# A change to a kernel

A Trainium2 kernel in raw Bass. Each change is traced through the code before it is run; then its result is given, and at the end why.

## The inputs

From the reference program:

~~~python
kernel_name = 'mk_seq_preln_d2_jaxref_r8_522aa0'
~~~

The reference program's inputs, by name, type and shape:

~~~text
L0_attn_encodings: float32 [32, 256, 128]
L0_attn_attn_W: float32 [128, 384]
L0_attn_attn_b: float32 [384]
L0_attn_out_W: float32 [128, 128]
L0_attn_out_b: float32 [128]
L0_ffn_gate: float32 [128, 8]
L0_ffn_W1: float32 [8, 128, 256]
L0_ffn_b1: float32 [8, 256]
L0_ffn_W2: float32 [8, 256, 128]
L0_ffn_b2: float32 [8, 128]
L1_attn_qkv_w: float32 [128, 384]
L1_attn_qkv_b: float32 [384]
L1_attn_out_w: float32 [128, 128]
L1_attn_out_b: float32 [128]
L1_ffn_gate_kernel: float32 [128, 8]
L1_ffn_w0_kernel: float32 [8, 128, 256]
L1_ffn_w1_kernel: float32 [8, 128, 256]
L1_ffn_wo_kernel: float32 [8, 256, 128]
~~~

## The kernel

This version passes the check below. Parts that the changes do not touch are left out, as marked.

~~~python
from contextlib import ExitStack
import concourse.bass as bass
from concourse import mybir
ALU = mybir.AluOpType
ACT = mybir.ActivationFunctionType
AX = mybir.AxisListType
F32 = mybir.dt.float32
F32R = mybir.dt.float32r
BF16 = mybir.dt.bfloat16
U32 = mybir.dt.uint32
I32 = mybir.dt.int32
P = 128
D = 128
SEQ = 256
TILES = SEQ // P
HEADS = 16
HD = D // HEADS
GROUPS = 4
SLOTS = HEADS // GROUPS
EXPERTS = 8
HID = 256
CHUNKS = HID // P
# ... lines 23 to 27 left out
RING = 3
VG, VC = 137, 32
VW = GROUPS * VG
ATTN_SLOTS = 12
UNITS = 3 * GROUPS
# ... lines 33 to 43 stand in the diff
        self.past = least >= count
        self.least = min(least, count - 1) if loop is None else least
        self.number = self.least if loop is None else loop * unroll + least
        self.ring = self.least % RING
        self.turn = self.least // RING if loop is None else loop * (unroll // RING) + least // RING
# ... lines 49 to 59 stand in the diff
        for u in range(unroll):
            for slot in range(slots):
                work(lambda back, u=u: Batch(first + u - back, loop, count, unroll), slot)
    for i in range(count, count + deepest):
        for slot in range(slots):
            work(lambda back, i=i: Batch(i - back, None, count, unroll), slot)
            if also:
# ... lines 67 to 82 stand in the diff
    with ExitStack() as ctx:
        def sb(name, shape, dt=F32):
            return ctx.enter_context(nc.sbuf_tensor(name, shape, dt))
        def sem(name):
            return ctx.enter_context(nc.semaphore(name))
        X = sb("X", [P, BATCHES * TILES, D])
# ... lines 89 to 93 left out
        xn = sb("xn", [P, TILES, D])
# ... lines 95 to 114 left out
        ident = sb("ident", [P, P])
# ... lines 116 to 120 left out
        raw_up = sb("raw_up", [P, EXPERTS, HID])
# ... lines 122 to 131 left out
        x_row = sb("x_row", [P, RING, PICKS, TILES, ROW])
# ... lines 133 to 137 left out
        lane = sb("lane", [P, EXPERTS])
        hot = sb("hot", [P, PICKS, TILES, EXPERTS], BF16)
        taken = sb("taken", [P, RING, 3, EXPERTS], BF16)
        place = sb("place", [P, PICKS, TILES, EXPERTS])
        expert_rows = sb("expert_rows", [P, TILES, EXPERTS], BF16)
        row_at = sb("row_at", [P, RING, PICKS, TILES], U32)
        odds = sb("odds", [P, TILES, 2])
        both_odds = sb("both_odds", [P, TILES])
        before_b = sb("before_b", [P, P], BF16)
# ... lines 147 to 157 stand in the diff
        s_flat = up_part[:, :, :].rearrange("p e h -> p (e h)")
        z_flat = kz[:, :, :, :].rearrange("p a b c -> p (a b c)")
        p_flat = probs[:, :, :, :].rearrange("p a b c -> p (a b c)")
        d_flat = w_down[:, :, :, :].rearrange("p e c d -> p (e c d)")
        b_up_flat = b_up[:, :, :].rearrange("p e c -> p (e c)")
        def region(at, *shape):
            n = 1
            for a in shape:
                n *= a
            names = "abc"[:len(shape)]
            return p_flat[:, at:at + n].rearrange("p (" + " ".join(names) + ") -> p " + " ".join(names), **{k: a for k, a in zip(names, shape)})
        xs = region(0, UNROLL, TILES, ROW)
# ... lines 170 to 187 stand in the diff
            return up_flat(k, part)[:, e * HID:(e + 1) * HID]
        def up_raw(k, e):
# ... lines 190 to 196 stand in the diff
            t2_ps o_t_ok y_ps x_ok u_ps c_ok cu_ok os_ok b_ok st_ok ag_ok nm_ok rd_ok""".split()
        S = {n: sem("a_" + n) for n in names + ["r_ok"]}
        rnames = """shift_ok xn_ok t_ps rt_ok lg_ps lg_ok top_ok pick_ok pick_f_ok hot_ok taken_ok next_ok
            odds_ok sum_ok id_ok g_ok tail_ok pos_ps place_ok row_ok""".split()
        R = {n: sem("r_" + n) for n in rnames}
        fnames = "t_ps xh_ok xl_ok up_ps silu_ok h_ok ht_ps ht_ok y_ps raw_ok y_ok".split()
        F = {n: sem("f_" + n) for n in fnames}
        rows_sent = [sem(f"rows_sent{r}") for r in range(RING)]
        written = [sem(f"written{r}") for r in range(RING)]
# ... lines 206 to 212 stand in the diff
        x_first, x_rest = sem("x_first"), sem("x_rest")
        w_attn = [sem("w_attn0"), sem("w_attn1")]
        w_raw_in = [sem("w_raw_in0"), sem("w_raw_in1")]
        w_gate_in, w_ffn_in, w_split = sem("w_gate_in"), sem("w_ffn_in"), sem("w_split")
        up_in, up2_in, up_hi, up_split = sem("up_in"), sem("up2_in"), sem("up_hi"), sem("up_split")
        masks_ok, consts_dve, kz_ok = sem("masks_ok"), sem("consts_dve"), sem("kz_ok")
        kz_zero, causal_ok, no_floor = sem("kz_zero"), sem("causal_ok"), sem("no_floor")
        b_v_wide, b_v_ps, b_out_ok = sem("b_v_wide"), sem("b_v_ps"), sem("b_out_ok")
# ... lines 221 to 224 left out
        def after(eng, s, b, per, count, base):
            if b.exists:
                eng.wait_ge(s, b.number * per + (base * per + count))
            elif b.past:
                eng.wait_ge(s, b.number * per + (base * per + per))
# ... lines 230 to 233 left out
        def after_norms(eng, s, first, second, layer):
            done = layer * (BATCHES + LAG) + 1
# ... lines 236 to 239 left out
            else:
                eng.wait_ge(s, first.number + done)
# ... lines 242 to 245 left out
        def v_view(r, kt, n):
            return v_pad[:, r, kt, :].rearrange("p (g x) -> p g x", g=GROUPS)[:, :, 0:SLOTS * VC]\
# ... lines 248 to 264 stand in the diff
        def _(sp):
            sp.dma_start(X[:, 0:FIRST * TILES, :], x_view[:, 0:FIRST * TILES, :]).then_inc(x_first, 16)
            for layer in range(2):
# ... lines 268 to 271 left out
                sp.dma_start(b_out[:, layer, :], w["out_b"][layer].partition_broadcast(P)).then_inc(w_attn[layer], 16)
            sp.dma_start(X[:, FIRST * TILES:, :], x_view[:, FIRST * TILES:, :]).then_inc(x_rest, 16)
# ... lines 274 to 278 left out
            def load_down(layer):
                sp.dma_start(w_down[:, :, :, :], w["down"][layer].rearrange("e (c p) d -> p e c d", p=P)).then_inc(w_ffn_in, 16)
# ... lines 281 to 286 stand in the diff
            for layer in range(2):
                base = layer * BATCHES
                def step(at, slot):
                    b = at(0)
                    if layer and b.exists:
                        if b.least == 0:
                            for r in range(RING):
                                sp.wait_ge(written[r], 32 * (GRANULES // RING))
# ... lines 295 to 317 left out
                                  .then_inc(stacks_in[b.ring], 16)
                pipeline(sp, BATCHES, 4 + layer, 1, step)
# ... lines 320 to 341 stand in the diff
                            after(sp, F["t_ps"], back, 1, 1, layer * GRANULES)
                            sp.sem_inc(sp_passed)
                        base_row = sp.value_load(tables[0:1, 0, bass.ds(b.number, 1)], min_val=0, max_val=SPILL)
# ... lines 345 to 351 stand in the diff
            for r in range(RING):
                sp.wait_ge(written[r], 2 * 32 * (GRANULES // RING))
            sp.wait_ge(F["y_ps"], 2 * GRANULES)
            sp.wait_ge(F["y_ok"], 2 * GRANULES)
# ... lines 356 to 365 left out
        def _(pool):
            done = [0]
# ... lines 368 to 378 left out
            nc.gpsimd.affine_select(out=one_rows[:, :], in_=one_rows[:, :], compare_op=ALU.is_ge, fill=0.0,
                                    base=97, pattern=[[2, HEADS]], channel_multiplier=-1).then_inc(masks_ok, 1)
            link(nc.gpsimd.memset(mask, 0.0))
            nc.gpsimd.affine_select(out=mask, in_=mask, compare_op=ALU.is_ge, fill=NEG,
                                    base=0, pattern=[[-1, P]], channel_multiplier=1).then_inc(masks_ok, 1)
            link(nc.gpsimd.memset(later[:, :, :], 1.0))
            nc.gpsimd.memset(ones_b[:, :], 1.0)
            nc.gpsimd.affine_select(out=before_b[:, :], in_=later[:, 1, :], compare_op=ALU.is_gt, fill=0.0,
# ... lines 387 to 393 stand in the diff
            link(nc.gpsimd.memset(spare[:, :, :], 0.0))
            nc.gpsimd.memset(spare[:, :, D + 1:D + 2], 1.0).then_inc(spare_ok, 1)
            nc.gpsimd.affine_select(out=later[:, 0, :], in_=later[:, 0, :], compare_op=ALU.is_gt, fill=0.0,
                                    base=0, pattern=[[-1, P]], channel_multiplier=1).then_inc(masks_ok, 1)
            nc.gpsimd.memset(neg_max[:, :, 0, 1:3, :], FLOOR)
            link(nc.gpsimd.memset(neg_max[:, :, 1, 2, :], FLOOR))
# ... lines 400 to 406 stand in the diff
            ins.then_inc(kz_zero, 1)
            pool.wait_ge(masks_ok, 3)
            nc.gpsimd.tensor_copy(mask_b[:, :], mask)
            nc.gpsimd.tensor_copy(ident_b[:, :], ident[:, :]).then_inc(causal_ok, 1)
            def parts(layer):
# ... lines 412 to 428 left out
                def row_ids(b):
                    after(pool, R["xn_ok"], b, 1, 1, base)
# ... lines 431 to 439 stand in the diff
                        after(pool, R["row_ok"], b, 1, 1, base)
# ... lines 441 to 444 left out
                    nc.gpsimd.indirect_dma_start(out=rows_dram, out_offset=bass.IndirectOffsetOnAxis(ap=row_at[:, b.ring, s, t:t + 1], axis=0),
                                                 in_=x_row[:, b.ring, s, t, :], in_offset=None).then_inc(rows_sent[b.ring], 16)
                def select_unit(b, g, kind):
# ... lines 448 to 450 left out
                    nc.gpsimd.affine_select(out=view, in_=view, compare_op=ALU.is_ge, fill=0.0, base=0,
                                            pattern=[[0, SLOTS], [1, P]], channel_multiplier=-1).then_inc(S["p_sel"], 1)
                def attention(at, slot, ahead=None):
                    b0, b2, b3, b4, b5, b6, b7 = at(0), at(2), at(3), at(4), at(5), at(6), at(7)
# ... lines 455 to 475 left out
                    if slot == 2 and b0.exists:
# ... lines 477 to 480 left out
                        nc.gpsimd.tensor_tensor(tiles(b0), tiles(b0), b_out[:, layer, :].unsqueeze(1).broadcast_to([P, TILES, D]),
                                                ALU.add).then_inc(S["b_ok"], 1)
                def feed_forward(at, slot):
                    b = at(5)
                    if b.exists:
                        after(pool, F["y_ok"], b, 1, 1, layer * GRANULES)
                        pool.sem_inc(pool_passed)
                        for t in range(TILES):
# ... lines 489 to 497 stand in the diff
            act.wait_ge(consts_dve, 1)
# ... lines 499 to 502 left out
            def norm_t_hi(b, base):
                after(act, S["t_ps"], b, 1, 1, base)
                nc.scalar.activation(xt_hi[:, b.ring, :], ps[:, BA, 0:SEQ], ACT.Copy).then_inc(S["xt_hi_ok"], 1)
            def parts(layer):
                base = layer * BATCHES
                def attention(at, slot, ahead=None):
                    b0, b1, b2, b3, b4, b5, b6 = (at(i) for i in range(7))
# ... lines 510 to 579 left out
                def feed_forward(at, slot):
                    b1, b2, b3, b4, b5 = (at(i) for i in range(1, 6))
                    if b1.exists:
                        after(act, F["t_ps"], b1, 1, 1, fbase)
                        after(act, F["up_ps"], at(4), 1, 1, fbase)
                        nc.scalar.activation(xt_hi[:, b1.ring, :], ps[:, BX, 0:SEQ], ACT.Copy).then_inc(F["xh_ok"], 1)
                    if b5.exists:
                        after(act, *((F["y_ps"] if layer else F["raw_ok"]), b5, 1, 1, 0 if layer == 0 else fbase))
                        past = at(8)
                        if past.exists:
                            act.wait_ge(written[past.ring], (granule_turn(past, layer) + 1) * 32)
# ... lines 591 to 597 stand in the diff
                        after(act, F["ht_ps"], b4, 1, 1, fbase)
                        nc.scalar.activation(h_rows[:, b2.pair, :], ps[:, BU[0][b2.pair], :], ACT.Silu).then_inc(F["silu_ok"], 1)
# ... lines 600 to 610 stand in the diff
                    if e == 0 and k == 0:
                        act.wait_ge(S["st_ps"], BATCHES * UNITS * (layer + 1))
                        act.wait_ge(up_in, 16 * (layer + 1))
# ... lines 614 to 629 stand in the diff
            for layer in range(2):
# ... lines 631 to 633 left out
                nc.tensor.matmul(ps[:, BR, layer * D:(layer + 1) * D], o_norm[:, layer, :], w_out[:, layer, :], start=True, stop=True, skip_group_check=True).then_inc(b_v_ps, 1)
            def parts(layer):
# ... lines 636 to 643 left out
                def attention(at, slot, ahead=None):
                    b0, b1, b2, b3, b4, b5, b6, b7 = (at(i) for i in range(8))
# ... lines 646 to 772 left out
                    if slot == 10 and b6.exists:
                        if b6.least == 0 and layer == 0:
                            pe.wait_ge(lanes_ok, 4)
                        after(pe, R["next_ok"], b6, 1, 1, base)
                        after(pe, S["qk_lo_ok"], b0, 1, 1, base)
# ... lines 778 to 803 stand in the diff
                        for k in range(ups):
                            for t in range(TILES):
                                for j, (a, part) in enumerate(((xt_hi, 0), (xt_lo, 0), (xt_hi, 1))):
                                    ins = nc.tensor.matmul(ps[:, BU[k][b2.pair], t * HID:(t + 1) * HID], a[:, b2.ring, t * P:(t + 1) * P], up_flat(k, part)[:, bass.ds(off, HID)],
                                                           start=(j == 0), stop=(j == 2), skip_group_check=True)
                        ins.then_inc(F["up_ps"], 1)
# ... lines 810 to 835 stand in the diff
            for r in range(RING):
                nc.vector.memset(v_pad[:, r, :, :], 0.0)
            nc.vector.memset(m_pad[:, :, :].bitcast(F32), 0.0)
# ... lines 839 to 844 stand in the diff
                for g in range(GROUPS):
# ... lines 846 to 864 left out
            def parts(layer):
# ... lines 866 to 914 left out
                        nc.vector.tensor_reduce(taken[:, (b.ring + 1) % RING, 0, :], taken[:, b.ring, :, :].rearrange("p a e -> p e a"), AX.X, ALU.add).then_inc(R["next_ok"], 1)
# ... lines 916 to 922 left out
                def attention(at, slot, ahead=None):
                    b0, b1, b2, b3, b4, b5, b6 = (at(i) for i in range(7))
# ... lines 925 to 997 left out
                    if slot == 7 and b4.exists:
                        after(dve, S["y_ps"], b4, 1, 1, base)
                        after(dve, S["b_ok"], b4, 1, 1, base)
                        nc.vector.tensor_tensor(tiles(b4), tiles(b4), ps[:, BR, SEQ:2 * SEQ].rearrange("p (t d) -> p t d", t=TILES), ALU.add).then_inc(S["x_ok"], 1)
                    if slot == 0 and b6.exists:
                        after(dve, R["lg_ps"], b6, 1, 1, base)
                        nc.vector.tensor_copy(lg[:, :, :], ps[:, BR, LG].rearrange("p (t e) -> p t e", t=TILES)).then_inc(R["lg_ok"], 1)
                    if slot == 1 and b6.exists:
                        if b6.least == 0:
# ... lines 1007 to 1015 stand in the diff
                        tail = x_row[:, b6.ring, :, :, D]
                        nc.vector.tensor_reduce(both_odds[:, :], odds[:, :, :], AX.X, ALU.add).then_inc(R["sum_ok"], 1)
                        after(dve, R["sum_ok"], b6, 1, 1, base)
                        nc.vector.reciprocal(tail[:, 0, :], both_odds[:, :]).then_inc(R["g_ok"], 1)
# ... lines 1020 to 1068 stand in the diff
                        after(dve, F["up_ps"], b4, 1, 1, fbase)
                        nc.vector.tensor_tensor(xt_lo[:, b1.ring, :], ps[:, BX, 0:SEQ], xt_hi[:, b1.ring, :].bitcast(F32), ALU.subtract).then_inc(F["xl_ok"], 1)
# ... lines 1071 to 1077 stand in the diff
                        if layer:
                            after(dve, F["silu_ok"], b2, 1, 1, 0)
                            nc.vector.tensor_tensor(h_rows[:, b2.pair, :], h_rows[:, b2.pair, :], ps[:, BU[1][b2.pair], :], ALU.mult).then_inc(F["h_ok"], 1)
                        else:
                            nc.vector.tensor_copy(h_rows[:, b2.pair, :], ps[:, BU[0][b2.pair], :]).then_inc(F["h_ok"], 1)
                return attention, prepare, table, feed_forward
            def last():
                for i in range(BATCHES // 4):
                    part = X[:, i * 4 * TILES:(i + 1) * 4 * TILES, :]
# ... lines 1087 to 1103 left out
    b0, b1 = i["L0_attn_attn_b"], i["L1_attn_qkv_b"]
# ... lines 1105 to 1125 left out
~~~

## The check

Each version is built for the chip and then run in the instruction-level simulator with its race detector on. The run must end, and the outputs must be finite and agree with the reference within bounds. A version can fail by a data race, a semaphore race, a deadlock, NaN or inf, wrong values, a read of memory that it has not written, or a refusal by the build. The simulator fills memory that was never written with NaN and refuses most reads of bytes that still belong to an earlier tile.

## Change 1, to the kernel above

~~~diff
--- before.py
+++ after.py
@@ -33,11 +33,19 @@
 PICKS = 2
 GRANULE = 256
 TOKENS = 32 * SEQ
-GRANULES = 72
+EARLY = 26
+GRANULES_A = ((EARLY * 512 + 8 * 255) // GRANULE)
+GRANULES_B = (((32 - EARLY) * 512 + 8 * 255) // GRANULE)
+GRANULES = GRANULES_A + GRANULES_B
 UNROLL = 12
-STRIDE = TOKENS + GRANULE
+STRIDE = GRANULE + TOKENS
 ROW = D + 2
 SPILL = EXPERTS * STRIDE
+TURN_AT = ({(3, 4): 0, (3, 8): 1, (4, 1): 2, (4, 4): 3, (4, 7): 4, (4, 10): 5, (5, 1): 6, (5, 4): 7, (5, 7): 8, (5, 10): 9,
+            (6, 1): 10, (6, 4): 11, (6, 7): 12, (6, 10): 13, (7, 3): 14, (7, 7): 15, (7, 10): 16},
+           {(3, 5): 0, (3, 9): 1, (4, 5): 2, (4, 9): 3, (5, 5): 4, (5, 8): 5, (5, 11): 6, (6, 1): 7, (6, 3): 8, (6, 5): 9,
+            (6, 7): 10, (6, 9): 11, (6, 11): 12, (7, 2): 13, (7, 5): 14, (7, 8): 15, (7, 11): 16})
+LAST_STATIC = 17
 class Batch:
     def __init__(self, least, loop, count, unroll=RING):
         self.exists = least >= 0 and least < count
@@ -49,11 +57,11 @@
         self.pair = self.least % 2
         self.six = self.least % UNROLL
         self.sixth = self.least // UNROLL if loop is None else loop + least // UNROLL
-def pipeline(eng, count, deepest, slots, work, also=None, unroll=RING):
+def pipeline(eng, count, deepest, slots, work, also=None, unroll=RING, done=0):
     first = deepest
     while (count - first) % unroll:
         first += 1
-    for i in range(first):
+    for i in range(done, first):
         for slot in range(slots):
             work(lambda back, i=i: Batch(i - back, None, count, unroll), slot)
     with eng.Fori(0, (count - first) // unroll) as loop:
@@ -67,16 +75,24 @@
                 also(i, slot)
 def run(eng, count, blocks, last):
     for layer, (attention, prepare, table, feed_forward) in enumerate(blocks):
+        turns = TURN_AT[layer]
         def with_attention(i, slot):
-            if i == count + 3 + layer and slot < EXPERTS:
-                prepare(0, slot)
+            step = i - count - layer
+            if step == 2 and slot >= 9:
+                for k in range(3 * (slot - 9), min(3 * (slot - 8), EXPERTS)):
+                    prepare(0, k)
+            if layer and step == 3 and slot >= 8:
+                for k in range(2 * (slot - 8), 2 * (slot - 7)):
+                    prepare(1, k)
+            table(step, slot)
+            if (step, slot) in turns:
+                feed_forward(lambda back: Batch(turns[(step, slot)] - back, None, GRANULES, UNROLL), 0)
         def shifted(at, slot):
             attention(at, slot)
         def after_combine(at, slot):
             attention(lambda back: at(back + 1), slot, at(0))
         pipeline(eng, count, 8 + layer, ATTN_SLOTS, after_combine if layer else shifted, with_attention)
-        table()
-        pipeline(eng, GRANULES, 8, 1, feed_forward, unroll=UNROLL)
+        pipeline(eng, GRANULES, 8, 1, feed_forward, unroll=UNROLL, done=len(turns))
     last()
 def build(nc, w, x_dram, out_dram):
     BATCHES = x_dram.shape[0]
@@ -147,11 +163,12 @@
         ones_b = sb("ones_b", [P, P], BF16)
         steps32 = sb("steps32", [P, 32])
         tri8 = sb("tri8", [P, EXPERTS, EXPERTS])
-        j_lane = sb("j_lane", [P, GRANULES])
+        j_lane = sb("j_lane", [P, GRANULES_A])
         spare = sb("spare", [P, PICKS, ROW])
         y_back = sb("y_back", [P, PICKS, TILES, D])
         tables = sb("tables", [P, 4, GRANULES], I32)
-        starts = sb("starts", [P, EXPERTS], I32)
+        ends = sb("ends", [P, 2, 2, EXPERTS])
+        start_e = sb("start_e", [P, EXPERTS + 1])
         mask = y_back[:, 0, 0, :]
         q_flat = q_stack[:, :, :, :].rearrange("p a b c -> p (a b c)")
         k_flat = halves[:, :, :, :].rearrange("p a b c -> p (a b c)")
@@ -170,18 +187,22 @@
         h_rows = region(3120, 2, TILES * HID)
         h_t = region(4144, 2, CHUNKS * SEQ)
         y_row = region(5168, RING, TILES, D)
-        b_down = x_row[:, :, :, :, :].rearrange("p r s t c -> p (r s t c)")[:, 0:EXPERTS * D]
+        b_down = raw_up[:, :, :].rearrange("p e h -> p (e h)")[:, 0:EXPERTS * D]
         raw_b = region(4096, EXPERTS, HID)
         back4 = [p_flat[:, a:a + 2048].rearrange("p (s t d) -> p s t d", s=PICKS, d=D) for a in (0, 2048, 4096)]
-        need_e, upto_e = (p_flat[:, a:a + EXPERTS] for a in (8, 16))
-        many_e = region(64, EXPERTS, 32)
-        sums_e = region(320, EXPERTS, EXPERTS)
-        past_j = region(384, GRANULES, EXPERTS)
-        gone_j = region(960, GRANULES, EXPERTS)
-        e_j, g_j, b_j = (p_flat[:, a:a + GRANULES] for a in (1536, 1608, 1680))
+        def table_space(part):
+            span = GRANULES_B if part else GRANULES_A
+            flat, small = y_back[:, :, :, :].rearrange("p s t d -> p (s t d)"), xn[:, :, :].rearrange("p t d -> p (t d)")
+            count_e, need_e, upto_e, delta_e = (small[:, a:a + EXPERTS] for a in (0, 8, 16, 24))
+            sums_e = small[:, 32:32 + EXPERTS * EXPERTS].rearrange("p (a b) -> p a b", a=EXPERTS)
+            e_j, b_j = (small[:, a:a + span] for a in (96, 96 + GRANULES_A))
+            many_e = flat[:, 0:EXPERTS * 32].rearrange("p (a b) -> p a b", a=EXPERTS)
+            past_j = flat[:, 0:span * EXPERTS].rearrange("p (a b) -> p a b", a=span)
+            places = (count_e, many_e, need_e, sums_e, upto_e, delta_e, past_j, past_j, e_j, b_j)
+            return places
         rows_dram = nc.dram_tensor("rows_dram", [SPILL + GRANULE, ROW], F32, kind="Internal").ap()
         back_dram = nc.dram_tensor("back_dram", [PICKS * TOKENS, D], F32, kind="Internal").ap()
-        back_view = [back_dram[s * TOKENS:(s + 1) * TOKENS, :].rearrange("(n p) d -> p n d", p=P) for s in range(PICKS)]
+        back_view = [back_dram[s * TOKENS:(s + 1) * TOKENS, :].rearrange("(p n) d -> p n d", p=P) for s in range(PICKS)]
         def up_flat(k, part):
             return ((q_flat, s_flat), (k_flat, z_flat))[k][part]
         def up_w(k, part, e):
@@ -190,7 +211,7 @@
             return (raw_b if k else raw_up)[:, e, :]
         ps = ctx.enter_context(nc.psum_tensor("ps", [P, 8, 512], F32))
         BS, BT, BO, BA, BR = (0, 1, 6), (2, 3), 4, 5, 7
-        BU, BH, BX, BY = ((2, 3), (4, 7)), (0, 1), 6, 5
+        BU, BH, BX, BY = ((2, 3), (4, 1)), 0, 6, (1, 7)
         LG, PO = slice(SEQ, SEQ + 16), slice(496, 512)
         names = """ln_mv rstd_ok xn_ok t_ps xt_hi_ok xt_lo_ok qk_ps qk_hi_ok qk_lo_ok
             v_ps v_ok s_ps s_max m_ok mt_ps m_rep st_ps p_exp p_sel pv_ok o_rows_ok ot_ps o_norm_ok
@@ -206,7 +227,7 @@
         xs_in = [sem(f"xs_in{r}") for r in range(UNROLL)]
         y_in, combined, filled, b_in = sem("y_in"), sem("combined"), sem("filled"), sem("b_in")
         count_ps, table_ok, tab, spare_ok, lanes_ok = sem("count_ps"), sem("table_ok"), sem("tab"), sem("spare_ok"), sem("lanes_ok")
-        starts_ok = sem("starts_ok")
+        taken_zero = sem("taken_zero")
         last_in = [sem(f"last_in{r}") for r in range(RING)]
         last_a, last_ok, y_first = sem("last_a"), sem("last_ok"), sem("y_first")
         stacks_in = [sem(f"stacks_in{r}") for r in range(RING)]
@@ -248,17 +269,14 @@
                 .rearrange("p g (c y) -> p g c y", c=SLOTS)[:, :, :, 0:n]
         TURNS = [(BATCHES - r + RING - 1) // RING for r in range(RING)]
         FIRST = 4
-        TAB = 13
+        TAB = 17
         LAG = 5
         def turns_before(b, layer):
             return b.turn + layer * TURNS[b.ring]
         def xs_turn(b, layer):
-            return b.sixth + layer * (GRANULES // UNROLL)
+            return b.sixth + layer * ((GRANULES - b.six + UNROLL - 1) // UNROLL)
         def granule_turn(b, layer):
             return b.turn + layer * (GRANULES // RING)
-        def fill(eng, e):
-            at = eng.value_load(starts[0:1, e:e + 1], min_val=0, max_val=SPILL)
-            eng.dma_start(rows_dram[bass.ds(at, GRANULE), :].rearrange("(p t) c -> p t c", t=TILES), spare[:, :, :]).then_inc(filled, 16)
         x_view = x_dram.rearrange("b (t p) d -> p (b t) d", p=P)
         out_view = out_dram.rearrange("b (t p) d -> p (b t) d", p=P)
         @block.sync
@@ -281,6 +299,9 @@
             sp.wait_ge(w_split, 2)
             load_up(raw_up, w["up"][0][0], up_in)
             load_down(0)
+            sp.wait_ge(spare_ok, 1)
+            for k in range(EXPERTS + 1):
+                sp.dma_start(rows_dram[k * STRIDE:k * STRIDE + GRANULE, :].rearrange("(p t) c -> p t c", t=TILES), spare[:, :, :]).then_inc(filled, 16)
             def sp_queries(b, part):
                 sp.dma_start(q_stack[32 * part:32 * part + 32, b.ring, :, :].bitcast(F32), halves[:, b.ring, 2 * (part == 1), :].bitcast(F32))\
                   .then_inc(stacks_in[b.ring], 16)
@@ -320,22 +341,21 @@
                 sp.wait_ge(S["pv_ok"], BATCHES * GROUPS * (layer + 1))
                 if layer:
                     sp.dma_start(raw_b, w["up"][1][1].rearrange("e d h -> d e h")).then_inc(up2_in, 16)
-                sp.wait_ge(starts_ok, layer + 1)
-                if layer == 0:
-                    sp.wait_ge(spare_ok, 1)
-                    sp.dma_start(rows_dram[SPILL:SPILL + GRANULE, :].rearrange("(p t) c -> p t c", t=TILES), spare[:, :, :]).then_inc(filled, 16)
-                for e in range(EXPERTS // 2):
-                    fill(sp, e)
+                sp.wait_ge(table_ok, 2 * layer + 1)
                 for r in range(RING):
-                    sp.wait_ge(rows_sent[r], 64 * TURNS[r] * (layer + 1))
-                if layer == 0:
-                    sp.dma_start(b_down, w["b2"].rearrange("e d -> (e d)").partition_broadcast(P)).then_inc(b_in, 16)
-                sp.wait_ge(table_ok, layer + 1)
-                sp.wait_ge(filled, 16 * (1 + EXPERTS * (layer + 1)))
+                    sp.wait_ge(rows_sent[r], 64 * (TURNS[r] * layer + (EARLY - r + RING - 1) // RING))
+                sp.wait_ge(filled, 16 * (1 + EXPERTS))
                 def granule(at, slot):
                     b = at(0)
                     if b.exists:
                         back = at(UNROLL)
+                        if layer == 0 and b.least == 4:
+                            sp.wait_ge(up_split, EXPERTS)
+                            sp.dma_start(b_down, w["b2"].rearrange("e d -> (e d)").partition_broadcast(P)).then_inc(b_in, 16)
+                        if b.least == LAST_STATIC:
+                            for r in range(RING):
+                                sp.wait_ge(rows_sent[r], 64 * TURNS[r] * (layer + 1))
+                            sp.wait_ge(table_ok, 2 * layer + 2)
                         if back.exists:
                             sp.wait_ge(written[back.ring], (granule_turn(back, layer) + 1) * 32)
                             sp.sem_inc(sp_passed)
@@ -345,7 +365,7 @@
                         sp.dma_start(xs[:, b.six, :, :], rows_dram[bass.ds(base_row, GRANULE), :].rearrange("(p t) c -> p t c", t=TILES)).then_inc(xs_in[b.six], 16)
                 pipeline(sp, GRANULES, UNROLL, 1, granule, unroll=UNROLL)
                 if layer == 0:
-                    sp.wait_ge(up_split, EXPERTS)
+                    sp.wait_ge(F["raw_ok"], GRANULES)
                     load_up(raw_up, w["up"][1][0], up_in)
                     sp.wait_ge(F["y_ps"], GRANULES)
                     load_down(1)
@@ -387,7 +407,7 @@
                                     base=0, pattern=[[1, P]], channel_multiplier=-1).then_inc(lanes_ok, 1)
             nc.gpsimd.iota(lane[:, :], pattern=[[1, EXPERTS]], base=0, channel_multiplier=0, allow_small_or_imprecise_dtypes=True).then_inc(lanes_ok, 1)
             nc.gpsimd.iota(steps32[:, :], pattern=[[GRANULE, 32]], base=0, channel_multiplier=0, allow_small_or_imprecise_dtypes=True)
-            nc.gpsimd.iota(j_lane[:, :], pattern=[[1, GRANULES]], base=0, channel_multiplier=0, allow_small_or_imprecise_dtypes=True)
+            nc.gpsimd.iota(j_lane[:, :], pattern=[[1, GRANULES_A]], base=0, channel_multiplier=0, allow_small_or_imprecise_dtypes=True)
             link(nc.gpsimd.memset(tri8[:, :, :], 1.0))
             nc.gpsimd.affine_select(out=tri8[:, :, :], in_=tri8[:, :, :], compare_op=ALU.is_ge, fill=0.0, base=0,
                                     pattern=[[1, EXPERTS], [-1, EXPERTS]], channel_multiplier=0).then_inc(lanes_ok, 1)
@@ -400,7 +420,7 @@
             nc.gpsimd.affine_select(out=neg_max[:, :, 1, 2, :], in_=neg_max[:, :, 1, 2, :], compare_op=ALU.not_equal, fill=3e38,
                                     base=-(P - 1), pattern=[[0, RING], [0, HEADS]], channel_multiplier=1).then_inc(masks_ok, 1)
             for e in range(EXPERTS):
-                ins = nc.gpsimd.memset(expert_rows[:, :, e:e + 1], float(STRIDE // P * e))
+                ins = nc.gpsimd.memset(expert_rows[:, :, e:e + 1], float(STRIDE // P * e + GRANULE // P))
             ins.then_inc(lanes_ok, 1)
             for r in range(RING):
                 ins = nc.gpsimd.memset(kz[0:96, r, :, :].bitcast(F32), 0.0)
@@ -431,9 +451,9 @@
                     pool.sem_inc(pool_passed)
                     number = x_row[:, b.ring, :, :, D + 1].bitcast(I32)
                     if b.least == 0:
-                        ins = nc.gpsimd.iota(number, pattern=[[TOKENS, PICKS], [P, TILES]], base=0, channel_multiplier=1)
+                        ins = nc.gpsimd.iota(number, pattern=[[TOKENS, PICKS], [1, TILES]], base=0, channel_multiplier=TILES * BATCHES)
                     else:
-                        ins = nc.gpsimd.tensor_scalar(number, x_row[:, (b.ring + RING - 1) % RING, :, :, D + 1].bitcast(I32), SEQ, None, ALU.add)
+                        ins = nc.gpsimd.tensor_scalar(number, x_row[:, (b.ring + RING - 1) % RING, :, :, D + 1].bitcast(I32), TILES, None, ALU.add)
                     ins.then_inc(R["id_ok"], 1)
                 def send_row(b, k):
                     if k == 0:
@@ -489,9 +509,7 @@
                             nc.gpsimd.indirect_dma_start(out=back_dram, out_offset=bass.IndirectOffsetOnAxis(ap=xs[:, b.six, t, D + 1:D + 2].bitcast(U32), axis=0),
                                                          in_=y_row[:, b.ring, t, :], in_offset=None,
                                                          bounds_check=PICKS * TOKENS - 1, oob_is_err=False).then_inc(written[b.ring], 16)
-                def table():
-                    pass
-                return attention, lambda k, e: None, table, feed_forward
+                return attention, lambda k, e: None, lambda step, slot: None, feed_forward
             run(pool, BATCHES, [parts(0), parts(1)], lambda: None)
         @block.scalar
         def _(act):
@@ -591,7 +609,7 @@
                         elif layer and b5.least < RING:
                             act.wait_ge(written[b5.ring], 32 * (GRANULES // RING))
                         for t in range(TILES):
-                            ins = nc.scalar.activation(y_row[:, b5.ring, t, :], ps[:, BY, t * D:(t + 1) * D], ACT.Copy, scale=xs[:, b5.six, t, D:D + 1])
+                            ins = nc.scalar.activation(y_row[:, b5.ring, t, :], ps[:, BY[layer], t * D:(t + 1) * D], ACT.Copy, scale=xs[:, b5.six, t, D:D + 1])
                         ins.then_inc(F["y_ok"], 1)
                     if layer and b2.exists:
                         after(act, F["up_ps"], b2, 1, 1, fbase)
@@ -600,11 +618,14 @@
                     if layer == 0 and b3.exists:
                         if b3.least == 0:
                             act.wait_ge(w_gate_in, 48)
+                            act.wait_ge(table_ok, 2 * layer + 1)
+                        if b3.least == LAST_STATIC - 3:
+                            act.wait_ge(table_ok, 2 * layer + 2)
                         at_bias = act.value_load(tables[0:1, 3, bass.ds(b3.number, 1)], min_val=0, max_val=CHUNKS * (EXPERTS - 1))
                         after(act, F["ht_ps"], b3, 1, 1, fbase)
                         after(act, F["y_ps"], b5, 1, 1, fbase)
                         for ch in range(CHUNKS):
-                            ins = nc.scalar.activation(h_t[:, b3.pair, ch * SEQ:(ch + 1) * SEQ], ps[:, BH[0], ch * SEQ:(ch + 1) * SEQ], ACT.Relu,
+                            ins = nc.scalar.activation(h_t[:, b3.pair, ch * SEQ:(ch + 1) * SEQ], ps[:, BH, ch * SEQ:(ch + 1) * SEQ], ACT.Relu,
                                                        bias=b_up_flat[:, bass.ds(at_bias + ch, 1)])
                         ins.then_inc(F["ht_ok"], 1)
                 def prepare(k, e):
@@ -614,16 +635,7 @@
                     if e == 0 and k == 1:
                         act.wait_ge(up2_in, 16)
                     nc.scalar.activation(up_w(k, 0, e), up_raw(k, e), ACT.Copy).then_inc(up_hi, 1)
-                def table():
-                    act.wait_ge(starts_ok, layer + 1)
-                    act.wait_ge(spare_ok, 1)
-                    for e in range(EXPERTS // 2, EXPERTS):
-                        fill(act, e)
-                    if layer:
-                        for e in range(EXPERTS):
-                            prepare(1, e)
-                    act.wait_ge(table_ok, layer + 1)
-                return attention, prepare, table, feed_forward
+                return attention, prepare, lambda step, slot: None, feed_forward
             run(act, BATCHES, [parts(0), parts(1)], lambda: None)
         @block.tensor
         def _(pe):
@@ -778,26 +790,27 @@
                         after(pe, S["m_rep"], b2, 1, 1, base)
                         out = ps[:, BA, PO]
                         kept = taken[:, b6.ring, :, :]
+                        if b6.least in (EARLY, BATCHES - 1):
+                            counted = taken[:, (b6.ring if b6.least == EARLY else (b6.ring + 1) % RING), 0:1, :]
+                            nc.tensor.matmul(ps[:, BA, 0:2 * EXPERTS].rearrange("p (a e) -> p a e", a=2), ones_b[:, :], counted.broadcast_to([P, 2, EXPERTS]), start=True, stop=False, skip_group_check=True)
+                            nc.tensor.matmul(ps[:, BA, EXPERTS:2 * EXPERTS], ones_b[:, :], expert_rows[:, 0, :], start=False, stop=True, skip_group_check=True).then_inc(count_ps, 1)
                         nc.tensor.matmul(out, before_b[:, :], kept[:, 1:3, :].rearrange("p a e -> p (a e)"), start=True, stop=False, skip_group_check=True)
                         nc.tensor.matmul(out, ones_b[:, :], expert_rows[:, :, :].rearrange("p t e -> p (t e)"), start=False, stop=False, skip_group_check=True)
                         nc.tensor.matmul(out, ones_b[:, :], kept[:, 0:1, :].broadcast_to([P, TILES, EXPERTS]), start=False, stop=False, skip_group_check=True)
                         nc.tensor.matmul(out[:, EXPERTS:], ones_b[:, :], kept[:, 1, :], start=False, stop=True, skip_group_check=True).then_inc(R["pos_ps"], 1)
-                def table():
-                    after_all = BATCHES * (layer + 1)
-                    pe.wait_ge(R["next_ok"], after_all)
-                    pe.wait_ge(R["place_ok"], after_all)
-                    nc.tensor.matmul(ps[:, BA, 0:EXPERTS], ones_b[:, :], taken[:, BATCHES % RING, 0, :], start=True, stop=True, skip_group_check=True).then_inc(count_ps, 1)
-                    pe.wait_ge(table_ok, layer + 1)
-                    pe.wait_ge(S["x_ok"], after_all)
-                    pe.wait_ge(R["lg_ok"], after_all)
-                    pe.wait_ge(S["s_max"], after_all * UNITS)
-                    pe.wait_ge(w_ffn_in, 16 * (layer + 1))
-                    pe.wait_ge(up_split, EXPERTS * (1 + 2 * layer))
+                after_all = BATCHES * (layer + 1)
                 ups = 1 + layer
                 fbase = layer * GRANULES
                 def feed_forward(at, slot):
                     b0, b1, b2, b3, b4, b5 = (at(i) for i in range(6))
+                    if b0.least == LAST_STATIC:
+                        pe.wait_ge(table_ok, 2 * layer + 2)
                     if b2.exists:
+                        if b2.least == 0:
+                            pe.wait_ge(table_ok, 2 * layer + 1)
+                            pe.wait_ge(S["p_exp"], after_all * UNITS)
+                            pe.wait_ge(S["o_rows_ok"], after_all)
+                            pe.wait_ge(up_split, EXPERTS * (1 + 2 * layer))
                         off = pe.value_load(tables[0:1, 1, bass.ds(b2.number, 1)], min_val=0, max_val=(EXPERTS - 1) * HID)
                         after(pe, F["xl_ok"], b2, 1, 1, fbase)
                         after(pe, F["h_ok"], b4, 1, 1, fbase)
@@ -810,26 +823,34 @@
                     if b3.exists:
                         after(pe, F["h_ok"], b3, 1, 1, fbase)
                         after(pe, F["ht_ok"], b4, 1, 1, fbase)
+                        if b3.least == 0:
+                            pe.wait_ge(S["s_max"], after_all * UNITS)
                         for ch in range(CHUNKS):
                             for t in range(TILES):
-                                ins = nc.tensor.transpose(ps[:, BH[0], ch * SEQ + t * P:ch * SEQ + (t + 1) * P], h_rows[:, b3.pair, t * HID + ch * P:t * HID + (ch + 1) * P], ident[:, :])
+                                ins = nc.tensor.transpose(ps[:, BH, ch * SEQ + t * P:ch * SEQ + (t + 1) * P], h_rows[:, b3.pair, t * HID + ch * P:t * HID + (ch + 1) * P], ident[:, :])
                         ins.then_inc(F["ht_ps"], 1)
                     if b4.exists:
+                        if b4.least == 0:
+                            pe.wait_ge(w_ffn_in, 16 * (layer + 1))
+                            if layer:
+                                pe.wait_ge(R["lg_ok"], after_all)
                         off = pe.value_load(tables[0:1, 1, bass.ds(b4.number, 1)], min_val=0, max_val=(EXPERTS - 1) * HID)
                         after(pe, F["ht_ok"], b4, 1, 1, fbase)
                         after(pe, F["y_ok"], b5, 1, 1, fbase)
                         for t in range(TILES):
                             for ch in range(CHUNKS):
-                                ins = nc.tensor.matmul(ps[:, BY, t * D:(t + 1) * D], h_t[:, b4.pair, ch * SEQ + t * P:ch * SEQ + (t + 1) * P],
+                                ins = nc.tensor.matmul(ps[:, BY[layer], t * D:(t + 1) * D], h_t[:, b4.pair, ch * SEQ + t * P:ch * SEQ + (t + 1) * P],
                                                        d_flat[:, bass.ds(off + ch * P, D)], start=(ch == 0), stop=(ch == 1), skip_group_check=True)
                         ins.then_inc(F["y_ps"], 1)
                     if b0.exists:
                         pe.wait_ge(xs_in[b0.six], (xs_turn(b0, layer) + 1) * 16)
+                        if b0.least == 0:
+                            pe.wait_ge(S["s_max"], after_all * UNITS)
                         after(pe, F["xl_ok"], b1, 1, 1, fbase)
                         for t in range(TILES):
                             ins = nc.tensor.transpose(ps[:, BX, t * P:(t + 1) * P], xs[:, b0.six, t, 0:D], ident[:, :])
                         ins.then_inc(F["t_ps"], 1)
-                return attention, lambda k, e: None, table, feed_forward
+                return attention, lambda k, e: None, lambda step, slot: None, feed_forward
             run(pe, BATCHES, [parts(0), parts(1)], lambda: None)
         @block.vector
         def _(dve):
@@ -839,6 +860,7 @@
             nc.vector.memset(fill_bias[:, :], FILL)
             nc.vector.memset(mv[:, :, :, :], 1.0)
             nc.vector.memset(odds[:, :, :], 1.0)
+            nc.vector.memset(start_e[:, EXPERTS:EXPERTS + 1], 2.0 * SPILL)
             nc.vector.memset(taken[:, :, :, :], 0.0).then_inc(dve_chain, 1)
             dve.wait_ge(dve_chain, 1)
             for r in range(RING):
@@ -1007,9 +1029,9 @@
                             if layer == 0:
                                 pass
                             else:
-                                dve.wait_ge(count_ps, 1)
-                                nc.vector.memset(taken[:, 0, 0, :], 0.0).then_inc(tab, 1)
-                                dve.wait_ge(tab, TAB + 1)
+                                dve.wait_ge(count_ps, 2)
+                                nc.vector.memset(taken[:, 0, 0, :], 0.0).then_inc(taken_zero, 1)
+                                dve.wait_ge(taken_zero, 1)
                         choose(b6, at(7))
                     if slot == 8 and b6.exists:
                         after(dve, R["odds_ok"], b6, 1, 1, base)
@@ -1020,49 +1042,76 @@
                         after(dve, R["g_ok"], b6, 1, 1, base)
                         nc.vector.tensor_tensor(tail[:, 1, :], tail[:, 0, :], odds[:, :, 0], ALU.mult).then_inc(R["tail_ok"], 1)
                     if slot == 11 and b6.exists:
+                        if b6.least in (EARLY, BATCHES - 1):
+                            part = int(b6.least != EARLY)
+                            dve.wait_ge(count_ps, 2 * layer + part + 1)
+                            nc.vector.tensor_copy(ends[:, part, :, :].rearrange("p a e -> p (a e)"), ps[:, BA, 0:2 * EXPERTS]).then_inc(tab, 1)
                         rows_of(b6)
                 def prepare(k, e):
                     dve.wait_ge(up_hi, EXPERTS * (layer + k) + e + 1)
                     nc.vector.tensor_tensor(up_w(k, 1, e), up_raw(k, e), up_w(k, 0, e).bitcast(F32), ALU.subtract).then_inc(up_split, 1)
-                def table():
-                    done = [TAB * layer + (1 if layer else 0)]
-                    def chained(ins):
-                        done[0] += 1
+                def table(step, slot):
+                    if step == 1 and slot >= 6:
+                        table_part(0, slot - 5)
+                    if step == 2 and slot <= 10:
+                        table_part(0, slot + 7)
+                    if step == 6 and slot <= 8:
+                        table_part(1, 2 * slot + 1)
+                        if slot < 8:
+                            table_part(1, 2 * slot + 2)
+                def table_part(part, k):
+                    count_e, many_e, need_e, sums_e, upto_e, delta_e, past_j, gone_j, e_j, b_j = table_space(part)
+                    first, span = (0, GRANULES_A) if part == 0 else (GRANULES_A, GRANULES_B)
+                    to = tables[:, :, first:first + span]
+                    dve.wait_ge(tab, TAB * (2 * layer + part) + k)
+                    if k == 1 and part == 0:
+                        ins = nc.vector.tensor_copy(count_e, ends[:, 0, 0, :])
+                    if k == 1 and part == 1:
+                        ins = nc.vector.tensor_tensor(count_e, ends[:, 1, 0, :], ends[:, 0, 0, :], ALU.subtract)
+                    if k == 2:
+                        ins = nc.vector.tensor_tensor(many_e, count_e.unsqueeze(2).broadcast_to([P, EXPERTS, 32]), steps32[:, :].unsqueeze(1).broadcast_to([P, EXPERTS, 32]), ALU.is_gt)
+                    if k == 3:
+                        ins = nc.vector.tensor_reduce(need_e, many_e, AX.X, ALU.add)
+                    if k == 4:
+                        ins = nc.vector.tensor_tensor(sums_e, tri8[:, :, :], need_e.unsqueeze(1).broadcast_to([P, EXPERTS, EXPERTS]), ALU.mult)
+                    if k == 5:
+                        ins = nc.vector.tensor_reduce(upto_e, sums_e, AX.X, ALU.add)
+                    if k == 6:
+                        ins = nc.vector.scalar_tensor_tensor(out=start_e[:, 0:EXPERTS], in0=upto_e, scalar=-float(GRANULE), in1=ends[:, part, 1, :], op0=ALU.mult, op1=ALU.add)
+                    if k == 7:
+                        ins = nc.vector.tensor_tensor(delta_e, start_e[:, 1:EXPERTS + 1], start_e[:, 0:EXPERTS], ALU.subtract)
+                    if k == 8:
+                        ins = nc.vector.tensor_tensor(past_j, upto_e.unsqueeze(1).broadcast_to([P, span, EXPERTS]), j_lane[:, 0:span].unsqueeze(2).broadcast_to([P, span, EXPERTS]), ALU.is_le)
+                    if k == 9:
+                        ins = nc.vector.tensor_reduce(e_j, past_j, AX.X, ALU.add)
+                    if k == 10:
+                        ins = nc.vector.tensor_tensor(gone_j, past_j, delta_e.unsqueeze(1).broadcast_to([P, span, EXPERTS]), ALU.mult)
+                    if k == 11:
+                        ins = nc.vector.tensor_reduce(b_j, gone_j, AX.X, ALU.add)
+                    if k == 12:
+                        ins = nc.vector.scalar_tensor_tensor(out=b_j, in0=j_lane[:, 0:span], scalar=float(GRANULE), in1=b_j, op0=ALU.mult, op1=ALU.add)
+                    if k == 13:
+                        ins = nc.vector.tensor_scalar(to[:, 0, :], b_j, start_e[:, 0:1], float(SPILL), ALU.add, ALU.min)
+                    if k == 14:
+                        ins = nc.vector.tensor_scalar(e_j, e_j, float(EXPERTS - 1), None, ALU.min)
+                    if k >= 15:
+                        ins = nc.vector.tensor_scalar(to[:, k - 14, :], e_j, float((HID, D, CHUNKS)[k - 15]), None, ALU.mult)
+                    if k < 17:
                         ins.then_inc(tab, 1)
-                        dve.wait_ge(tab, done[0])
-                    dve.wait_ge(count_ps, layer + 1)
-                    counts = ps[:, BA, 0:EXPERTS]
-                    nc.vector.scalar_tensor_tensor(out=starts[:, :], in0=lane[:, :], scalar=float(STRIDE), in1=counts, op0=ALU.mult, op1=ALU.add).then_inc(starts_ok, 1)
-                    chained(nc.vector.tensor_tensor(many_e, counts.unsqueeze(2).broadcast_to([P, EXPERTS, 32]), steps32[:, :].unsqueeze(1).broadcast_to([P, EXPERTS, 32]), ALU.is_gt))
-                    chained(nc.vector.tensor_reduce(need_e, many_e, AX.X, ALU.add))
-                    chained(nc.vector.tensor_tensor(sums_e, tri8[:, :, :], need_e.unsqueeze(1).broadcast_to([P, EXPERTS, EXPERTS]), ALU.mult))
-                    chained(nc.vector.tensor_reduce(upto_e, sums_e, AX.X, ALU.add))
-                    chained(nc.vector.tensor_tensor(past_j, upto_e.unsqueeze(1).broadcast_to([P, GRANULES, EXPERTS]), j_lane[:, :].unsqueeze(2).broadcast_to([P, GRANULES, EXPERTS]), ALU.is_le))
-                    chained(nc.vector.tensor_reduce(e_j, past_j, AX.X, ALU.add))
-                    chained(nc.vector.tensor_tensor(gone_j, past_j, need_e.unsqueeze(1).broadcast_to([P, GRANULES, EXPERTS]), ALU.mult))
-                    chained(nc.vector.tensor_reduce(g_j, gone_j, AX.X, ALU.add))
-                    chained(nc.vector.tensor_tensor(g_j, j_lane[:, :], g_j, ALU.subtract))
-                    chained(nc.vector.tensor_scalar(g_j, g_j, float(GRANULE), None, ALU.mult))
-                    chained(nc.vector.scalar_tensor_tensor(out=b_j, in0=e_j, scalar=float(STRIDE), in1=g_j, op0=ALU.mult, op1=ALU.add))
-                    chained(nc.vector.tensor_scalar(tables[:, 0, :], b_j, float(SPILL), None, ALU.min))
-                    chained(nc.vector.tensor_scalar(e_j, e_j, float(EXPERTS - 1), None, ALU.min))
-                    for i, by in ((1, HID), (2, D), (3, CHUNKS)):
-                        ins = nc.vector.tensor_scalar(tables[:, i, :], e_j, float(by), None, ALU.mult)
-                    assert done[0] == TAB * (layer + 1) + (1 if layer else 0)
-                    ins.then_inc(table_ok, 1)
-                    dve.wait_ge(table_ok, layer + 1)
-                    if layer:
-                        for e in range(EXPERTS):
-                            prepare(1, e)
+                    else:
+                        ins.then_inc(table_ok, 1)
                 fbase = layer * GRANULES
                 def feed_forward(at, slot):
                     b1, b2, b3, b4, b5 = (at(i) for i in range(1, 6))
                     if layer == 0 and b5.exists:
                         if b5.least == 0:
                             dve.wait_ge(b_in, 16)
+                            dve.wait_ge(table_ok, 2 * layer + 1)
+                        if b5.least == LAST_STATIC - 5:
+                            dve.wait_ge(table_ok, 2 * layer + 2)
                         off = dve.value_load(tables[0:1, 2, bass.ds(b5.number, 1)], min_val=0, max_val=(EXPERTS - 1) * D)
                         after(dve, F["y_ps"], b5, 1, 1, fbase)
-                        y = ps[:, BY, 0:TILES * D].rearrange("p (t d) -> p t d", t=TILES)
+                        y = ps[:, BY[layer], 0:TILES * D].rearrange("p (t d) -> p t d", t=TILES)
                         nc.vector.tensor_tensor(y, y, b_down[:, bass.ds(off, D)].unsqueeze(1).broadcast_to([P, TILES, D]), ALU.add).then_inc(F["raw_ok"], 1)
                     if b1.exists:
                         after(dve, F["xh_ok"], b1, 1, 1, fbase)
@@ -1071,7 +1120,7 @@
                     if layer and b3.exists:
                         after(dve, F["ht_ps"], b3, 1, 1, fbase)
                         after(dve, F["y_ps"], b5, 1, 1, fbase)
-                        nc.vector.tensor_copy(h_t[:, b3.pair, :], ps[:, BH[0], :]).then_inc(F["ht_ok"], 1)
+                        nc.vector.tensor_copy(h_t[:, b3.pair, :], ps[:, BH, :]).then_inc(F["ht_ok"], 1)
                     if b2.exists:
                         after(dve, F["up_ps"], b2, 1, 1, fbase)
                         after(dve, F["ht_ps"], b4, 1, 1, fbase)
~~~

### Trace

1. The diff, in order.
- Constants: `GRANULES` becomes A + B, `STRIDE` is re-added, and `TURN_AT` and `LAST_STATIC` are new.
- `pipeline` gains `done`. `run` interleaves `prepare`, `table` and 17 feed-forward turns with the attention tail.
- Buffers: `j_lane`, `ends`, `start_e`; table scratch moves to `y_back` and `xn`; `b_down` moves to `raw_up`; `back_view` is re-ordered.
- Banks: `BU`, `BH`, `BY`. Semaphores: `taken_zero` replaces `starts_ok`, and `TAB` is 17.
- SP: spare rows are filled once; waits on `table_ok`, `rows_sent` and `up_split` change.
- Pool: `expert_rows` offset and row numbers. ACT and PE: first-granule waits, and the count matmuls move into slot 10.
- DVE: `ends` copy in slot 11, table in 17 pieces.

2. Granule counts. A = (26*512+2040)//256 = 59 and B = (6*512+2040)//256 = 19, so the total is 78. 78 divides by 3, giving 26 per ring. `first` reaches 18 because 60 % 12 = 0, and `done=17` leaves i=17 static, exactly where `b0.least == 17`, `b3.least == 14` and `b5.least == 12` fire. `xs_turn` for layer 1 adds 7 for slots 0 to 5 and 6 for slots 6 to 11, in total 78. The counts agree.

3. Row addresses. `expert_rows` is 66e+2, at most 464, an even number that bf16 holds. Summed over 128 partitions it gives 8448e+256. `start_e` = end - 256*upto, so granule j of expert e begins at end - 256*(upto - j), never below 8448e, where a spare block lies. Past the last expert `start_e[8]` = 2*SPILL makes `min` choose SPILL, the ninth filled block. Layer 1 reads no stale rows, since every granule stops at its end.

4. Does a B granule rewrite rows of an A granule? Yes, with the same values. ACT waits for `written` of the granule three back before refilling `y_row`, and Pool issues after `y_ok`, so distant scatters are ordered. In ordinary routing the two granules of one expert are much more than three apart.

5. Row numbers: p*64 + 2b + t, against `"(p n) d -> p n d"` with n = 2b + t. They match.

6. Table counting. One `ends` copy plus k = 1..16 makes 17 on `tab`, equal to `TAB`; k = 17 goes to `table_ok`. Part A runs k 1..6 at step 1 and 7..17 at step 2. Part B runs k 1..17 at step 6. In layer 0, b6 = 26 is step 0 and b6 = 31 is step 5. In layer 1 `b6` is i-7, so i = 33 and i = 38 are steps 0 and 5 again. Each copy precedes its table part. Scratch: 59*8 = 472 of 512 floats in `y_back`, and `b_j` ends at 214 of 256 in `xn`. Last readers of `xn` and `y_back` in attention are in omitted lines.

7. `taken`: for b6 = 26 the ring slot holds the sum of batches 0 to 25; for b6 = 31 slot 2 is written by `next_ok`, which PE has awaited. Layer 1 zeroes slot 0 after `count_ps` 2. Ordered.

8. Can the new turns hang? Layer 0 turn 2 at (4, 1) needs `up_split` 8, produced at step 2 slots 9 to 11. Layer 1 turn 2 at (4, 5) needs 24, produced by step 3. `b_in` follows `up_split` on SP. The `st_ps` wait at (2, 9) depends on omitted unit placement; nothing printed shows a cycle.

9. Bank 5 (`BA`) at slot 10. PE runs the two count matmuls into `ps[:, BA, 0:16]`, the second with `.then_inc(count_ps, 1)`. The next PE instructions are the four `pos` matmuls into `out = ps[:, BA, PO]`, columns 496:512 of the same bank, ending in `R["pos_ps"]`. No wait lies between them. DVE at slot 11 does `dve.wait_ge(count_ps, 2 * layer + part + 1)` and reads `ps[:, BA, 0:2 * EXPERTS]`. Only afterwards comes `rows_of(b6)`, which consumes the positions. Does anything hold that read until the `pos` matmuls end?

10. Layer 0, b6 = 31, step 5: turn 9 sits at (5, 10). PE issues its `up_ps` after the `pos` matmuls, and DVE waits for that `up_ps` (b2 = 7, value 8) before slot 11. The Trainium skill (TensorE page) says matmuls complete in program order, so this occurrence is ordered.

11. Layer 1, b6 = 31, step 5: turns are at (5, 5), (5, 8) and (5, 11). Turn 5 is issued on PE before slot 10. Turn 6 at (5, 11) comes after the DVE copy. The attention units of `b2` (35) and later stages are past, so waits on them name totals already reached. DVE's printed slots 8 to 10 wait on `odds_ok`, `sum_ok`, `g_ok`, all its own chain. `count_ps` reaching 4 therefore leaves the `pos` matmuls free to write bank 5 while DVE reads it.

12. Do disjoint columns excuse this? The Trainium skill (PSUM page) states that a TensorE write and a VectorE read on one bank and quadrant collide even at disjoint columns. Both accesses span all 128 partitions. The removed `table` avoided this: after the count matmul PE waited for `table_ok`. The slot 11 copy at b6 = 26 has the same shape, though unit waits in omitted lines could order it.

13. Remaining banks. Layer 0 `BY` = 1 and `BH` = 0 wait for all `s_max`, and `BU` = 2, 3 for all `p_exp`. Layer 1 `BY` = 7 waits for `lg_ok`, whose columns 256:272 are disjoint from 0:256, a guard consistent with treating a bank as one unit. `raw_up` for `b_down` is guarded by `up_split` and `raw_ok`.

14. Weighing: arithmetic, tables and counts hold. The unguarded pair is the `ends` copy against the `pos` matmuls in bank 5, open in layer 1 at batch 31 on the printed lines. The forecast is a PSUM bank conflict reported as a data race, with doubt left for omitted waits.

Verdict before the run: it fails with a data race (chance of passing: 36 in 100).

### Result

The version failed with a data race.

~~~text
PsumBankConflict: PSUM bank conflict (core 0): DVE READ(ps) and the earlier PE WRITE(ps) both use PSUM bank 5, partitions 0-31, and nothing orders them: the earlier instruction is PE instruction #8858 and engine DVE is only synchronized with PE instructions through #8854.
Prior Instruction I-14478 :  PE Matmult out=[dt.float32@ps_set+3064:[[4096, 128], [1, 8]]] in=[dt.bfloat16@taken_set+32:[[72, 128], [1, 8]], dt.bfloat16@ones_b_set:[[128, 128], [1, 128]]] start_tensor_calc=False stop_tensor_calc=True tile_size=(128, 128) tile_position=(0, 0)  update:S[r_pos_ps]++1
Current Instruction I-20159 : DVE TensorCopy wait:S[count_ps]>=4 out=[dt.float32@ends_set+16:[[32, 128], [1, 16]]] in=[dt.float32@ps_set+2560:[[4096, 128], [1, 16]]]  update:S[tab]++1
~~~

## Trying a fix

Steps 9 and 11 found it: PE #8858, the last `pos` matmul (`r_pos_ps`, offset 3064), and the DVE copy waiting for `count_ps` >= 4 share bank 5, and DVE knows PE only through #8854. The copy must also wait for `pos_ps` of `b6`, at both batches.

~~~diff
--- before.py
+++ after.py
@@ -1046,4 +1046,5 @@
                             part = int(b6.least != EARLY)
                             dve.wait_ge(count_ps, 2 * layer + part + 1)
+                            after(dve, R["pos_ps"], b6, 1, 1, base)
                             nc.vector.tensor_copy(ends[:, part, :, :].rearrange("p a e -> p (a e)"), ps[:, BA, 0:2 * EXPERTS]).then_inc(tab, 1)
                         rows_of(b6)
~~~

The added wait covers #8858, the last write of slot 10, and serves batches 26 and 31 in both layers. PE reaches it without anything DVE issues after the copy, so no cycle appears, and no count changes. The copy stays ahead of `rows_of`, so later guards of bank 5 still cover it. The open risk is a fault in layer 1's feed-forward or in `last`, which the stopped run had not finished. Chance of passing: 80 in 100.

The patched version passed the check.

The pass confirms that waiting for `pos_ps` of `b6` closes the reported pair (the patched version was not run on a chip). The line cures the fault; it gives up only the overlap of the `ends` copy with the four position matmuls. The same line serves batch 26, where no run showed a fault. The forecast's "later guards of bank 5 still cover it" rests on left-out lines; the pass agrees with it only in the simulator.

## Why change 1 failed

The deciding rule is in both the message and the Trainium skill's PSUM page: two engines may not use one bank and quadrant at the same time, whatever the columns. The page says that a chip raises `PSUM_COLLISION` and that a colliding reader mostly gets wrong data, so the copied counts can be wrong there. Before the change, `table()` held PE at `pe.wait_ge(table_ok, layer + 1)` after its count matmul.

The trace in hindsight. Steps 9, 11 and 12 decided it. Step 11 calls `odds_ok`, `sum_ok` and `g_ok` "all its own chain", but the printed lines show a DVE increment only for `sum_ok` and `g_ok`. The increment of `odds_ok` is in omitted lines; whichever engine makes it, the message shows that it does not order the copy after the position matmuls.

Step 6 left the last attention readers of `xn` and `y_back` to omitted lines, and step 8 did the same for the unit placement behind `st_ps`. Step 4 rested partly on ordinary routing. The pass of the patched version settles these for the simulator and the checked inputs only. Step 12 left batch 26 open; the message names no such pair, and the added wait covers both batches.

When new matmuls with their own semaphore are put before existing matmuls into the same PSUM bank, check that each of those matmuls that writes a quadrant the reader on the other engine reads is ordered against that read, whatever its columns: for example, the reader waits for the last of them or for a later matmul, or they wait for the read.
